# A change to a kernel

A Trainium2 kernel in raw Bass. Each change is traced through the code before it is run; then its result is given, and at the end why.

## The inputs

From the reference program:

~~~python
kernel_name = 'mk_xattn_ffn_d4_seqx_r8_d4c251'
~~~

The reference program's inputs, by name, type and shape:

~~~text
x: float32 [32, 64, 128]
ctx_768: float32 [32, 64, 96]
mask_BxS_bf1: bool [32, 64]
mask_BxS2_bf1: bool [32, 64]
L0_xattn_Wq: float32 [128, 128]
L0_xattn_bq: float32 [128]
L0_xattn_Wk: float32 [96, 128]
L0_xattn_bk: float32 [128]
L0_xattn_Wv: float32 [96, 128]
L0_xattn_bv: float32 [128]
L0_xattn_Wo: float32 [128, 128]
L0_xattn_bo: float32 [128]
L0_ffn_w1: float32 [512, 128]
L0_ffn_conv_w: float32 [512, 1, 3]
L0_ffn_conv_b: float32 [512]
L0_ffn_w2: float32 [128, 512]
L1_xattn_Wq: float32 [128, 128]
L1_xattn_Wk: float32 [96, 128]
L1_xattn_Wv: float32 [96, 128]
L1_xattn_W_film_in: float32 [128, 256]
L1_xattn_b_film_in: float32 [256]
L1_xattn_W_film_out: float32 [128, 256]
L1_xattn_b_film_out: float32 [256]
L1_xattn_g_norm_in: float32 [128]
L1_xattn_b_norm_in: float32 [128]
L1_xattn_g_norm_out: float32 [128]
L1_xattn_b_norm_out: float32 [128]
L1_xattn_g_ffn: float32 [128]
L1_xattn_b_ffn: float32 [128]
L1_xattn_W1: float32 [128, 512]
L1_xattn_b1: float32 [512]
L1_xattn_W2: float32 [512, 128]
L1_xattn_b2: float32 [128]
L1_xattn_log_dt: float32 [128]
L1_xattn_A_re: float32 [128, 64]
L1_xattn_A_im: float32 [128, 64]
L1_xattn_C_re: float32 [128, 64]
L1_xattn_C_im: float32 [128, 64]
L1_xattn_D_skip: float32 [128]
L1_xattn_mod_gate: float32 []
L1_ffn_gate_w: float32 [128, 8]
L1_ffn_w1: float32 [8, 128, 512]
L1_ffn_b1: float32 [8, 512]
L1_ffn_w2: float32 [8, 512, 128]
L1_ffn_b2: float32 [8, 128]
L2_xattn_W_d2v: float32 [128, 96]
L2_xattn_b_d2v: float32 [128]
L2_xattn_W_img: float32 [128, 128]
L2_xattn_b_img: float32 [128]
L2_xattn_W_txt: float32 [128, 128]
L2_xattn_b_txt: float32 [128]
L2_xattn_W_att0: float32 [64, 128]
L2_xattn_b_att0: float32 [64]
L2_xattn_W_att1: float32 [64, 128]
L2_xattn_b_att1: float32 [64]
L2_xattn_W_f1: float32 [512, 256]
L2_xattn_b_f1: float32 [512]
L2_xattn_W_f2: float32 [128, 512]
L2_xattn_b_f2: float32 [128]
L2_ffn_w_gate: int32 [384, 128]
L2_ffn_w_up: int32 [384, 128]
L2_ffn_w_down: int32 [128, 384]
L3_xattn_w_q: float32 [128, 1024]
L3_xattn_w_k: float32 [96, 1024]
L3_xattn_w_v: float32 [96, 1024]
L3_xattn_w_o: float32 [1024, 128]
L3_xattn_b_o: float32 [128]
L3_ffn_gate_w: float32 [512, 128]
L3_ffn_up_w: float32 [512, 128]
L3_ffn_down_w: float32 [128, 512]
L3_ffn_s_in: float32 [1]
L3_ffn_s_in_down: float32 [1]
~~~

## The kernel

This version passes the check below. Parts that the changes do not touch are left out, as marked.

~~~python
from contextlib import ExitStack
import concourse.bass as bass
from concourse import mybir
import numpy as np
F32 = mybir.dt.float32
BF16 = mybir.dt.bfloat16
I32 = mybir.dt.int32
U8 = mybir.dt.uint8
ALU = mybir.AluOpType
ACT = mybir.ActivationFunctionType
AX = mybir.AxisListType
P = 128
B, S, D, DC = 32, 64, 128, 96
N = B * S
NT = N // P
CH = 512
NC = N // CH
TC = CH // P
EPS = 1e-5
ROUND = 1.5 * 2.0 ** 23
def columns(*parts):
    out, at = {}, 0
# ... lines 23 to 44 left out
class Steps:
    def __init__(self, eng, sem, base=0):
        self.eng, self.sem, self.base, self.n = eng, sem, base, 0
    def done(self, ins):
        ins.then_inc(self.sem, 1)
        self.n += 1
        self.eng.wait_ge(self.sem, self.base + self.n)
class Stream:
    def __init__(self, sb, name):
        self.data = sb(name, [P, NT, D])
        self.mv = sb(name + "_mean_var", [P, NT, 2])
        self.rstd = sb(name + "_rstd", [P, NT])
class Core:
    def __init__(self, nc, ctx, dram):
# ... lines 59 to 61 left out
        self.ctxT = self.sb("ctxT", [DC + 1, N])
# ... lines 63 to 71 left out
        self.rows = self.sb("bias_rows", [1, NROWS])
# ... lines 73 to 84 left out
        self.pack = {k: self.sb(f"params_{k}", [P, n], I32 if k == "l2f" else F32) for k, (_, n) in PACKS.items()}
        self.x_loaded = [self.sem(f"x_loaded{c}") for c in range(NC)]
        self.ctx_loaded = self.sem("ctx_loaded")
# ... lines 88 to 92 left out
        self.pack_loaded = {k: self.sem(f"params_loaded_{k}") for k in PACKS}
    def sb(self, name, shape, dt=F32):
# ... lines 95 to 100 stand in the diff
    def row(self, name):
        a, b = ROWS[name]
        return self.rows[0:1, a:b]
class Scratch:
    def __init__(self, core, stage):
        self.core, self.stage, self.stack, self.sems = core, stage, ExitStack(), []
# ... lines 107 to 113 left out
    def sb(self, name, shape, dt=F32):
        return self.stack.enter_context(self.core.nc.sbuf_tensor(f"{self.stage}_{name}", shape, dt))
    def ps(self, name, shape, dt=F32):
        bank = 2048 // (2 if dt == BF16 else 4)
        n = int(np.prod(shape[1:]))
        flat = self.stack.enter_context(self.core.nc.psum_tensor(f"{self.stage}_{name}", [P, -(-n // bank) * bank], dt))
        view = flat[0:shape[0], 0:n]
        if len(shape) == 2:
            return view
        axes = "abcd"[:len(shape) - 1]
        return view.rearrange(f"p ({' '.join(axes)}) -> p {' '.join(axes)}", **dict(zip(axes, shape[1:])))
# ... lines 125 to 127 left out
    def sems_of(self, names):
        return [self.sem(n) for n in names.split()]
def has(i, ahead, n):
    return not isinstance(i, int) or 0 <= i + ahead < n
def peeled(eng, n, body, last=1):
# ... lines 133 to 139 left out
def stage_load(core):
    nc, d = core.nc, core.dram
    with Scratch(core, "load") as s:
        stats, stats_ready = s.sb("stats", [P, NT, 6]), s.sem("stats_ready")
        with nc.Block() as block:
            @block.sync
            def _(sp):
                for c in range(NC):
                    at = slice(c * TC, (c + 1) * TC)
# ... lines 149 to 185 left out
        sp.dma_start(tile[:], d["rows"][0, a:b].partition_broadcast(P)).then_inc(core.out_bias_loaded, 16)
# ... lines 187 to 195 left out
    for half in range(2):
# ... lines 197 to 199 left out
    def __init__(self, s, name):
        self.s, self.name = s, name
    def sb(self, name, *a):
        return self.s.sb(f"{self.name}_{name}", *a)
    def sem(self, name):
        return self.s.sem(f"{self.name}_{name}")
    def sems_of(self, names):
        return [self.sem(n) for n in names.split()]
class Normed:
    def __init__(self, core, s, tiles=TC, stream=None):
        self.stream, self.tiles = stream or core.stream, tiles
        self.xn = s.sb("xn_" + self.stream.data.name, [P, tiles, D])
# ... lines 212 to 219 left out
    def __init__(self, core, s, free, tiles=TC, stream=None):
        self.stream, self.tiles, self.free = stream or core.stream, tiles, free
        s = Named(s, self.stream.data.name)
        self.xn = s.sb("xn", [P, tiles, D])
        self.minus = s.sb("minus_mean_rstd", [P, NT])
        self.minus_ready, self.xn_ready = s.sem("minus_mean_rstd_ready"), s.sem("xn_ready")
# ... lines 226 to 241 left out
    def __init__(self, core, s, sem, stream=None, tiles=1):
        self.stream, self.sem, self.tiles = stream or core.stream, sem, tiles
        s = Named(s, self.stream.data.name)
        self.stats, self.mv = s.sb("new_stats", [P, tiles, 6]), s.sb("new_mv", [P, tiles, 2])
        self.carrier = s.sb("carrier", [P, 1])
# ... lines 247 to 263 left out
def token_rstd(core, s, stream=None):
# ... lines 265 to 276 left out
def stage_l0_xattn(core, s4d):
    nc = core.nc
    H, DH = 16, 8
    J = H // 2
# ... lines 281 to 284 left out
    with Scratch(core, "l0x") as s:
# ... lines 286 to 292 left out
        E = [s.sb(f"E{u}", [P, H, S]) for u in range(2)]
# ... lines 294 to 300 left out
        inv = s.sb("inv", [P, P])
        oT = s.sb("oT", [P, P])
# ... lines 303 to 308 left out
        p_v = s.ps("p_v", [P, 2, J * DH])
        p_o = s.ps("p_o", [P, 2, P])
# ... lines 311 to 317 left out
        wv = core.value_weights[:].rearrange("p (a n) -> p a n", a=2)
# ... lines 319 to 388 left out
                def output(t):
                    pe.wait_ge(oT_ready, t + 1)
                    if t:
                        pe.wait_ge(x_done, t)
                    pe.matmul(p_out[:], oT[:], w("Wo"), start=True, stop=True).then_inc(y_done, 1)
# ... lines 394 to 433 left out
                def output(t):
                    dve.wait_ge(xb_ready, t + 1)
                    dve.wait_ge(y_done, t + 1)
                    dve.tensor_tensor(core.x[:, t, :], xb[t % 2][:], p_out[:], ALU.add).then_inc(x_done, 1)
# ... lines 438 to 483 left out
                def exps(t):
                    act.wait_ge(shifted, t + 1)
                    act.activation(E[t % 2][:], E[t % 2][:], ACT.Relu, scale=-1.0).then_inc(capped, 1)
                    act.wait_ge(capped, t + 1)
                    act.activation(E[t % 2][:], E[t % 2][:], ACT.Exp, scale=-SCALE).then_inc(exp_done, 1)
                def values(t):
                    act.wait_ge(v_done, t + 1)
                    if t:
                        act.wait_ge(pv_done, t)
                    for a in range(2):
                        rows = slice(a * S, (a + 1) * S)
                        act.copy(cells(t, rows)[:, :, :, a * DH:(a + 1) * DH],
                                 p_v[rows, :, :].rearrange("p b (j d) -> p b j d", d=DH)).then_inc(v_ready, 1)
                def probs(t):
                    act.wait_ge(turned, t + 1)
                    for half in range(2):
                        js = slice(half * J // 2, (half + 1) * J // 2)
                        act.copy(PT[:, js, :], p_probsT[:, js, :]).then_inc(PT_ready, 1)
# ... lines 502 to 569 left out
        self.core, NS = core, self.NS
# ... lines 571 to 590 left out
        v, w, st = self.v, self.w, Steps(dve, self.vector_steps)
# ... lines 592 to 596 left out
        dve.tensor_scalar(v["inv"], v["inv"], 2.0, None, ALU.mult).then_inc(self.inv_ready, 1)
        self.vector_done = st.n
    def angle_on_vector(self, dve):
        v, w, st = self.v, self.w, Steps(dve, self.vector_steps, self.vector_done)
# ... lines 601 to 609 left out
        st = Steps(pool, self.pool_steps)
# ... lines 611 to 625 left out
        st = Steps(pool, self.pool_steps, self.pool_done)
# ... lines 627 to 637 left out
        st = Steps(pool, self.pool_steps, self.pool_done)
# ... lines 639 to 704 left out
        peak, inv, up, deq1 = (s.sb(n, [P, TC]) for n in ("peak", "inv", "up", "deq1"))
# ... lines 706 to 716 left out
        hq = s.sb("hq", [P, K, CH], BF16)
# ... lines 718 to 947 left out
def stage_l1_attention(core, film_ctxT, mod, film, toeplitz, lags):
    nc = core.nc
    H, DH, TOPK = 4, 32, 32
# ... lines 951 to 960 left out
        score, left, E, probs = (s.sb(n, [P, H, S]) for n in ("score", "left", "E", "probs"))
        best = s.sb("best", [P, ROUNDS, H, 8])
        total, inv = s.sb("total", [P, H]), s.sb("inv", [P, H])
# ... lines 964 to 968 left out
        p_v, p_at = p_weigh[:, 0:D], p_weigh[:, D:D + S]
# ... lines 970 to 1006 left out
                def values(t):
                    if has(t, -1):
                        pe.wait_ge(AT_ready, t)
                        pe.wait_ge(v_ready, t)
                    pe.matmul(p_v, core.ctxT[0:DC, bass.ts(t, P)], w("Wv", DC), start=True, stop=True)
# ... lines 1012 to 1180 left out
        self.core, self.film_ctxT, self.mod = core, film_ctxT, mod
# ... lines 1182 to 1192 left out
        core, w, c = self.core, self.w, self.columns
# ... lines 1194 to 1226 left out
        for half, (a, b) in enumerate(((0, 4), (4, 6))):
            act.wait_ge(self.spread_done, half + 1)
            act.copy(self.spread[:, a:b, :].rearrange("p n d -> p (n d)"), p_film[:, 0:(b - a) * D]).then_inc(self.spread_ready, 1)
    def on_tensor(self, pe, p_film, t):
        if t == 0:
            pe.wait_ge(self.weights_ready, 4)
        if t:
            pe.wait_ge(self.by_token_ready, t)
        pe.wait_ge(self.c_ready, t + 1)
        pe.matmul(p_film[:, 0:2 * D], self.film_ctxT[:, t * P:(t + 1) * P], self.weights[:].rearrange("p n d -> p (n d)"),
                  start=True, stop=True).then_inc(self.film_done, 1)
    def on_scalar(self, act, p_film, t):
        if t:
            act.wait_ge(self.modulated, 3 * t)
        act.wait_ge(self.film_done, t + 1)
        act.copy(self.by_token.rearrange("p n d -> p (n d)"), p_film[:, 0:2 * D]).then_inc(self.by_token_ready, 1)
# ... lines 1243 to 1253 left out
    def __init__(self, core, sb, sem):
        self.matrix = sb("toeplitz", [P, S, D])
        self.lags = core.nc.dram_tensor("s4d_lags", (2 * S, D), F32, kind="Internal").ap()
        self.turned, self.lags_ready, self.lags_written = (sem("toeplitz_" + n) for n in ("turned", "lags_ready", "lags_written"))
        self.loaded = [sem(f"toeplitz_loaded{g}") for g in range(self.GROUPS)]
# ... lines 1259 to 1265 left out
def stage_l1_mix(core, film, toeplitz, text):
# ... lines 1267 to 1269 left out
    BLOCK = PER // NC
    with Scratch(core, "l1m") as s:
        scale_out, z = s.sb("scale_out", [P, NT, D]), text.data
        spent = film.film_ctxT[:, 0:BLOCK * P].rearrange("p (i h n) -> p i h n", i=BLOCK, h=2)
# ... lines 1274 to 1278 left out
        minus_ready, film_done, out_ready, z_ready, z_offset, blanked, conv_done, lines_ready, turned, scaled_ready, stored, stats_ready = s.sems_of(
            "minus_ready film_done out_ready z_ready z_offset blanked conv_done lines_ready turned scaled_ready stored stats_ready")
# ... lines 1281 to 1387 left out
        gain, bias, inner = (s.sb(n, [P, D]) for n in ("gain", "bias", "inner_bias"))
# ... lines 1389 to 1393 left out
        x_turned, hT_ready, h_done, g_ready, y_done, stored, rows_done, rows_ready, offset_added, inner_added, centered = s.sems_of(
            "x_turned hT_ready h_done g_ready y_done stored rows_done rows_ready offset_added inner_added centered")
# ... lines 1396 to 1398 left out
        level2 = TernaryWeights(core, s, s.ps("bank", [P, CH]))
# ... lines 1400 to 1515 left out
        sb = lambda name, shape: stack.enter_context(nc.sbuf_tensor(f"l1_{name}", shape, F32))
# ... lines 1517 to 1529 left out
        self.core, self.E = core, E
        self.lower, self.before = sb("lower", [P, P]), sb("before", [P, NT, E])
# ... lines 1532 to 1543 left out
        core, E = self.core, self.E
# ... lines 1545 to 1552 left out
    def on_tensor(self, pe):
        core = self.core
        pe.wait_ge(self.drawn, 1)
        pe.matmul(self.p_count[:, 0:40], core.ones[:], self.lower[:, 0:40], start=True, stop=True)
        pe.matmul(self.p_count[:, 40:41], self.lower[:], core.ones[:, 0:1], start=True, stop=True).then_inc(self.counted, 1)
    def on_vector(self, dve):
        core, E = self.core, self.E
# ... lines 1560 to 1578 left out
def stage_l1_experts(core, moe, images):
    nc = core.nc
    E, K, J = 8, 4, moe.TILES
# ... lines 1582 to 1585 left out
    with ExitStack() as stack:
        def kept(name, shape, dt=F32):
            return stack.enter_context(nc.sbuf_tensor(f"l1g_{name}", shape, dt))
        rows = kept("rows", [P, NT, 2, moe.WIDTH])
# ... lines 1590 to 1934 left out
    def __init__(self, core, s, bank):
        self.core, self.bank, s = core, bank, Named(s, "ternary")
        self.w = lambda name: core.w("l2x", name)
        self.sums, self.over, self.under = (s.sb(n, [P, 7]) for n in ("sums", "over", "under"))
        self.negative = s.sb("negative", [P, 1024])
        self.sums_ready, self.sums_done, self.sums_read, self.rows_done, self.steps = (
            s.sem(n) for n in ("sums_ready", "sums_done", "sums_read", "rows_done", "steps"))
    def on_tensor(self, pe, slot):
        core = self.core
# ... lines 1944 to 1958 left out
        core = self.core
# ... lines 1960 to 1965 left out
        st = self.st
# ... lines 1967 to 1987 left out
    def __init__(self, core, s, bank=None, peaks=None):
        self.core = core
        self.peaks = s.sb("peaks", [P, P]) if peaks is None else peaks
        self.one = s.sb("peak", [1, 1])
        bank = s.ps("p_peaks", [P, CH]) if bank is None else bank
        self.p_row, self.p_all = bank[:, 0:P], bank[:, P:P + 1]
        self.peaks_ready, self.row_done, self.one_ready, self.all_done = s.sems_of("peaks_ready row_done one_ready all_done")
    def on_tensor(self, pe, n):
        core = self.core
        pe.wait_ge(self.peaks_ready, n + 1)
        pe.transpose(self.p_row[:], self.peaks[:], core.ident[:]).then_inc(self.row_done, 1)
        pe.wait_ge(self.one_ready, n + 1)
        pe.matmul(self.p_all[:], core.ones_row[:], self.one[:], start=True, stop=True).then_inc(self.all_done, 1)
# ... lines 2001 to 2006 left out
class Images:
    def __init__(self, core, sb):
        self.core = core
        self.w = lambda name, rows=P: core.w("l2x", name, rows)
        names = ("ctx", "vis", "img", "x", "cat", "h")
        self.avg, self.imgq = sb("avg", [P, B]), sb("imgq", [P, N], BF16)
        self.scale, self.inv = ({n: sb(f"{kind}_{n}", [P, 1]) for n in names} for kind in ("scale", "inv"))
        self.deq = {n: sb(f"deq_{n}", [P, 1]) for n in ("vis", "img", "txt", "att0", "att1", "f1", "f2")}
# ... lines 2015 to 2047 left out
    def on_scalar(self, act, part):
        which, done, ready, out, bias = ((("vis", self.vis_done, self.vis_ready, self.vis, "b_d2v"),
                                          ("img", self.img_done, self.img_ready, self.img, "b_img"))[part])
# ... lines 2051 to 2060 left out
    def on_vector(self, dve, part):
        core, gs, wmean, deq = self.core, self.gs, self.core.ternary_mean, self.deq
# ... lines 2063 to 2078 left out
        if part == 2:
# ... lines 2080 to 2089 left out
            for a, n in (("att0", ATT0), ("att1", ATT1)):
# ... lines 2091 to 2096 stand in the diff
    with ExitStack() as stack:
        def kept(name, shape, dt=F32):
            return stack.enter_context(nc.sbuf_tensor(f"l2k_{name}", shape, dt))
        wmean, wq, dup, bias_rows = core.ternary_mean, core.ternary, core.ternary_twice, core.l2_bias_rows
        avg, imgq, scale, inv, deq = images.avg, images.imgq, images.scale, images.inv, images.deq
        fusedT = kept("fusedT", [P, N])
        attention = ExitStack()
        def brief(name, shape, dt=F32):
            return attention.enter_context(nc.sbuf_tensor(f"l2k_{name}", shape, dt))
        xqT = brief("xqT", [P, N], BF16)
        k_all = [brief(f"k{a}", [P, N]) for a in range(2)]
        with Scratch(core, "l2a") as s:
            on_act_rstd, on_dve_rstd = token_rstd(core, s)
            gs = GlobalScale(core, s)
            mid = s.sb("mid", [P, N])
            xn, xq = s.sb("xn", [P, NT, D]), s.sb("xq", [P, NT, D], BF16)
# ... lines 2113 to 2118 stand in the diff
                @block.tensor
                def _(pe):
                    def keys(n):
# ... lines 2122 to 2124 left out
                        pe.matmul(p_mm[n % 2][:], dup[a][:].rearrange("p a n -> p (a n)"), imgq[:, c * CH:(c + 1) * CH],
# ... lines 2126 to 2132 stand in the diff
                            last = pe.transpose(p_t[half][:, i, :], xq[:, half * 8 + i, :], core.ident_bf[:])
                        last.then_inc(x_turned, 1)
                @block.scalar
                def _(act):
                    on_act_rstd(act)
                    for n in range(2 * NC):
                        a, c = divmod(n, NC)
# ... lines 2140 to 2145 stand in the diff
                            .then_inc(xqT_ready, 1)
# ... lines 2147 to 2150 left out
                def _(dve):
# ... lines 2152 to 2171 left out
                    for half in range(2):
                        at = slice(half * 8, (half + 1) * 8)
                        rows = lambda tile: tile[:, at, :].rearrange("p t d -> p (t d)")
                        st.done(dve.tensor_scalar(mid[:, half * 1024:(half + 1) * 1024], rows(xn), inv["x"][:, 0:1], ROUND, ALU.mult, ALU.add))
                        dve.tensor_scalar(rows(xq), mid[:, half * 1024:(half + 1) * 1024], ROUND, None, ALU.subtract).then_inc(xq_ready, 1)
                    st.done(dve.tensor_scalar(deq["txt"][:], scale["x"][:], wmean[:, TXT:TXT + 1], None, ALU.mult))
        SCALE = D ** -0.5
        PAIR = 2
        with Scratch(core, "l2b") as s:
            F = s.sb("F", [P, N])
            ktok = [s.sb(f"ktok{u}", [P, TC, D]) for u in range(PAIR)]
            sh = [s.sb(f"shifted{u}", [P, TC, S]) for u in range(PAIR)]
# ... lines 2184 to 2191 stand in the diff
                "ET_ready o_done F_ready zeroed")
            both = range(PAIR)
            def steps(body):
                for pair in range(NC // PAIR):
                    for a in range(2):
                        body(pair, a, lambda u, pair=pair, a=a: (2 * pair + a) * PAIR + u, lambda u, pair=pair: pair * PAIR + u)
            def tile(c, i):
                return slice(c * CH + i * P, c * CH + (i + 1) * P)
            with nc.Block() as block:
                @block.tensor
                def _(pe):
# ... lines 2203 to 2212 left out
                    def body(pair, a, number, chunk):
                        if a == 0:
                            for u in both:
                                if pair:
                                    pe.wait_ge(k_ready, number(u) + 1 - PAIR)
# ... lines 2218 to 2220 left out
                        for u in both:
                            if a == 1:
                                pe.wait_ge(F_ready, number(u) + 1 - PAIR)
                            for i in range(TC):
                                for b in range(2):
                                    at = slice(chunk(u) * CH + i * P + b * S, chunk(u) * CH + i * P + (b + 1) * S)
                                    last = pe.matmul(p_s[u][b * S:(b + 1) * S, i, :], F[:, at], k_all[a][:, at], start=True, stop=True)
# ... lines 2228 to 2233 stand in the diff
                                last = pe.transpose(p_e[u][:, i, :], E[u][:, i, :, :].rearrange("p b k -> p (b k)"), core.ident[:])
                            last.then_inc(E_turned, 1)
                        for u in both:
# ... lines 2237 to 2243 left out
                def _(act):
                    def body(pair, a, number, chunk):
                        if a == 0:
                            for u in both:
# ... lines 2248 to 2256 stand in the diff
                    steps(body)
                @block.gpsimd
                def _(pool):
                    for u in both:
                        pool.memset(E[u][:], 0.0).then_inc(zeroed, 1)
                @block.vector
                def _(dve):
# ... lines 2264 to 2270 left out
                    def body(pair, a, number, chunk):
# ... lines 2272 to 2291 left out
                        for u in both:
                            dve.wait_ge(o_done, number(u) + 1)
                            at = slice(chunk(u) * CH, (chunk(u) + 1) * CH)
# ... lines 2295 to 2297 left out
                        if a == 0:
                            keys(1, lambda u: number(u) + PAIR)
                    dve.wait_ge(zeroed, PAIR)
                    steps(body)
        attention.close()
# ... lines 2303 to 2315 stand in the diff
            f1 = wq[F1][:].rearrange("p (k n) -> p k n", k=2)
            f2 = wq[F2][:].rearrange("p (k n) -> p k n", k=K)
# ... lines 2318 to 2324 stand in the diff
                            if c:
                                pe.wait_ge(h_ready, (c - 1) * K + k + 1)
# ... lines 2327 to 2333 stand in the diff
                            pe.wait_ge(stored, (c - 1) * STORE_STEPS + 1)
                        for i in range(TC):
                            for k in range(K):
# ... lines 2337 to 2352 stand in the diff
                    def with_bias(c):
                        if has(c, -1, NC):
                            pool.wait_ge(stored, (c - 1) * STORE_STEPS + 1)
                        pool.tensor_tensor(xb[:], core.x[:, bass.ts(c, TC), :], wide(bias_rows[2][:].unsqueeze(1), [P, TC, D]), ALU.add)\
                            .then_inc(xb_ready, 1)
# ... lines 2358 to 2361 left out
                def _(dve):
                    st = Steps(dve, steps_sem)
                    dve.wait_ge(zeroed, 1)
                    st.done(dve.tensor_reduce(pk[:, 0:1], fusedT[:], AX.X, ALU.max, apply_absolute_value=True))
                    st.done(dve.tensor_reduce(pk[:, 1:2], avg[:], AX.X, ALU.max, apply_absolute_value=True))
                    dve.tensor_tensor(gs.peaks[:, 0:1], pk[:, 0:1], pk[:, 1:2], ALU.max).then_inc(gs.peaks_ready, 1)
                    gs.on_vector(dve, st, 0, scale["cat"][:], inv["cat"][:])
# ... lines 2369 to 2376 stand in the diff
                    st.done(last)
# ... lines 2378 to 2380 left out
                    def hidden(c):
                        if has(c, -1, NC):
                            dve.wait_ge(hq_ready, c)
                        dve.tensor_scalar(hr[:], h[:, :, bass.ts(c, CH)], inv["h"][:, 0:1], ROUND, ALU.mult, ALU.add).then_inc(hr_ready, 1)
                        if has(c, -1, NC):
                            dve.wait_ge(y_done, c)
# ... lines 2387 to 2396 left out
def stage_l2_ffn(core):
    nc = core.nc
    F, K = 384, 3
    with Scratch(core, "l2f") as s:
# ... lines 2401 to 2407 left out
        w_ready, xn_ready, x_turned, xnT_ready, gate_done, g_ready, up_done, h_ready, y_done, stored = s.sems_of(
# ... lines 2409 to 2472 left out
def stage_l3_xattn(core, xq):
    nc = core.nc
    H, DH = 16, 64
    J = H // 2
    HALF = J // 2
    SCALE = DH ** -0.5
    w = lambda name, rows=P: core.w("l3x", name, rows)
    with Scratch(core, "l3x") as s:
        on_act_rstd, on_dve_rstd = token_rstd(core, s)
        xn, xnT = s.sb("xn", [P, D]), s.sb("xnT", [P, P])
        qT = s.sb("qT", [P, J, P])
# ... lines 2484 to 2490 stand in the diff
        stats = s.sb("stats", [P, NT, 6])
        p_qk = s.ps("p_qk", [P, J, P])
        p_s = s.ps("p_s", [P, 2, J, S])
# ... lines 2494 to 2505 stand in the diff
            @block.tensor
            def _(pe):
                pe.wait_ge(core.pack_loaded["l3x"], 16)
                pe.wait_ge(core.swapped_wo_loaded, 32)
                pe.wait_ge(core.ctx_loaded, 16)
# ... lines 2511 to 2528 left out
                def scores(t):
# ... lines 2530 to 2532 left out
                    for j in range(J):
                        for a in range(2):
                            rows = slice(a * DH, (a + 1) * DH)
                            for b in range(2):
# ... lines 2537 to 2550 stand in the diff
                        pe.wait_ge(xnT_ready, t + 3)
                    for half in (1, 0):
                        if half == 0 and t:
                            pe.wait_ge(x_done, t)
                        for j in range(half * HALF, (half + 1) * HALF):
# ... lines 2556 to 2568 stand in the diff
                    pe.wait_ge(oT_ready, t + 1)
                    for j in range(J):
                        for b in range(2):
                            last = pe.matmul(p_t[b * S:(b + 1) * S, 0, :], oT[:, b, j, :], wo[b][:, j * D:(j + 1) * D],
                                             start=(j == 0), stop=(j == J - 1))
                    last.then_inc(y_done, 1)
# ... lines 2575 to 2577 left out
                scores(0)
                turn_input(1)
                keys(1)
# ... lines 2581 to 2593 stand in the diff
                    heads(t)
                output(NT - 1)
            @block.scalar
            def _(act):
                on_act_rstd(act)
                def inputs(t):
# ... lines 2600 to 2602 left out
                    act.copy(xnT[:], p_t[:, HALF, :]).then_inc(xnT_ready, 1)
                def keys(t):
                    for half in range(2):
                        js = slice(half * HALF, (half + 1) * HALF)
                        act.wait_ge(k_done, 2 * t + 1 + half)
                        act.copy(kT[t % 2][:, js, :], p_qk[:, js, :]).then_inc(kT_ready, 1)
                def queries(t):
                    if t:
                        act.wait_ge(s_done, t)
                    for half in range(2):
                        js = slice(half * HALF, (half + 1) * HALF)
                        act.wait_ge(q_done, 2 * t + 1 + half)
                        act.copy(qT[:, js, :], p_qk[:, js, :]).then_inc(qT_ready, 1)
# ... lines 2616 to 2629 stand in the diff
                inputs(1)
                keys(1)
                exps(0)
# ... lines 2633 to 2646 stand in the diff
                def normalized(t):
                    pool.wait_ge(inv_ready, t + 1)
                    if t:
                        pool.wait_ge(turned, 2 * t)
                    pool.tensor_tensor(Pn[:], E[:], wide(inv[:].rearrange("p a j -> p j a").unsqueeze(3), [P, J, 2, S]), ALU.mult)\
                        .then_inc(probs_ready, 1)
                def with_bias(t):
                    if t:
                        pool.wait_ge(x_done, t)
                    pool.tensor_tensor(xb[:], core.x[:, t, :], core.out_bias["l3_bo"][:], ALU.add).then_inc(xb_ready, 1)
# ... lines 2657 to 2663 left out
            def _(dve):
# ... lines 2665 to 2681 left out
                def totals(t):
                    dve.wait_ge(exp_done, t + 1)
                    dve.tensor_reduce(total[:], E[:].rearrange("p j a k -> p a j k"), AX.X, ALU.add).then_inc(total_ready, 1)
                    dve.wait_ge(total_ready, t + 1)
                    dve.reciprocal(inv[:], total[:]).then_inc(inv_ready, 1)
                def probs(t):
                    dve.wait_ge(turned, 2 * t + 1)
# ... lines 2689 to 2699 stand in the diff
                    dve.tensor_tensor(core.x[:, t, :], xb[:], p_t[:, 0, :], ALU.add).then_inc(x_done, 1)
                def stats_of(t):
                    dve.wait_ge(x_done, t + 1)
# ... lines 2703 to 2706 left out
                def rounded_input(t):
# ... lines 2708 to 2718 left out
                    if part == 3:
                        ahead.spread(dve, c)
# ... lines 2721 to 2723 left out
                shift(0)
# ... lines 2725 to 2740 stand in the diff
                        normed(t + 3)
                    if t:
                        moments(t - 1)
# ... lines 2744 to 2750 stand in the diff
                moments(NT - 1)
FP8_MAX, FP4_MAX = 448.0, 6.0
BLOCK = 16
# ... lines 2754 to 2756 left out
class Fp4:
    def __init__(self, s, name, n):
        self.nb = n // BLOCK
        self.amax, self.power, self.sc8, self.inv = (s.sb(f"{name}_{x}", [P, self.nb]) for x in ("amax", "power", "sc8", "inv"))
        self.a, self.big = s.sb(f"{name}_a", [P, n]), s.sb(f"{name}_big", [P, n])
# ... lines 2762 to 2767 left out
        amax, power, sc8, inv = self.amax[:], self.power[:], self.sc8[:], self.inv[:]
        st.done(dve.tensor_reduce(amax, self.blocks(x), AX.X, ALU.max, apply_absolute_value=True))
# ... lines 2770 to 2774 left out
        amax, power, sc8, inv = self.amax[:], self.power[:], self.sc8[:], self.inv[:]
# ... lines 2776 to 2784 left out
    def power_of(self, dve, st):
        a, big = self.a[:], self.big[:]
# ... lines 2787 to 2793 left out
class Fp4Weights:
    NAMES = ("gate", "up", "down")
    K = 4
    def __init__(self, core, s, bank):
        self.core, self.bank, s = core, bank, Named(s, "fp4w")
# ... lines 2799 to 2811 left out
    def on_tensor(self, pe, slot):
        core = self.core
        if slot == 1:
            pe.wait_ge(self.peaks_ready, 3)
            pe.transpose(self.bank[:, 0:P], self.peaks[:], core.ident[:]).then_inc(self.peak_done, 1)
        if slot == 2:
            pe.wait_ge(self.row_ready, 1)
            pe.matmul(self.bank[:, 0:3], self.row[:], core.ident[0:3, 0:3], start=True, stop=True).then_inc(self.all_done, 1)
# ... lines 2820 to 2825 left out
        core, NAMES, sw, alpha = self.core, self.NAMES, self.core.fp4_scale, self.core.fp4_alpha
# ... lines 2827 to 2833 left out
        st = self.st
# ... lines 2835 to 2850 left out
        x, gscale, st = self.w(self.NAMES[n]), self.core.fp4_scale[:, n:n + 1], self.st
# ... lines 2852 to 2866 left out
    def __init__(self, s, name, n, small=None):
# ... lines 2868 to 2871 left out
        self.step, self.sc8, self.inv = (s.sb(f"{name}_{x}", [P, self.nb]) for x in ("step", "sc8", "inv"))
# ... lines 2873 to 2925 left out
    def __init__(self, core, s, chunks):
        self.core, self.first = core, chunks[0]
        self.x = core.stream
        self.fx = Fp4Blocks(s, "x", CH)
        self.xn = s.sb("x_xn", [P, TC, D])
        self.v, self.y, self.half = (s.sb(f"x_{n}", [P, TC]) for n in ("var", "root", "half"))
        self.root_steps, self.xn_ready, self.xq_ready = s.sem("x_root_steps"), s.sem("x_xn_ready"), s.sem("x_xq_ready")
# ... lines 2933 to 2968 left out
def stage_l3_ffn(core, out_dram, written, xq):
# ... lines 2970 to 2973 left out
    HALF = TC // 2
    PAIRS = 2 * NC
    with Scratch(core, "l3fb") as s:
# ... lines 2977 to 2989 left out
        with nc.Block() as block:
# ... lines 2991 to 3080 left out
            def _(dve):
# ... lines 3082 to 3096 left out
                def output(c):
                    dve.wait_ge(y_done, 2 * c + 2)
                    for i in range(TC):
                        t = c * TC + i
                        dve.scalar_tensor_tensor(core.x[:, t, :], p_y[:, i, :], alpha[:, 2:3], core.x[:, t, :], ALU.mult, ALU.add)\
                            .then_inc(stored, 1)
# ... lines 3103 to 3130 left out
def build_program(nc, dram, out):
    with ExitStack() as ctx:
# ... lines 3133 to 3135 left out
        with ExitStack() as held:
# ... lines 3137 to 3149 stand in the diff
        stage_l3_ffn(core, out, written, xq)
def slabs(W, k):
    return W.reshape(k, P, W.shape[1]).transpose(1, 0, 2).reshape(P, k * W.shape[1])
# ... lines 3153 to 3203 left out
def kernel(**inputs):
# ... lines 3205 to 3208 left out
    dram = {name[3:]: nc.dram_tensor(name, a.shape, mybir.dt.from_np(a.dtype), kind="ExternalInput").ap()
# ... lines 3210 to 3214 left out
~~~

## The check

Each version is built for the chip and then run in the instruction-level simulator with its race detector on. The run must end, and the outputs must be finite and agree with the reference within bounds. A version can fail by a data race, a semaphore race, a deadlock, NaN or inf, wrong values, a read of memory that it has not written, or a refusal by the build. The simulator fills memory that was never written with NaN and refuses most reads of bytes that still belong to an earlier tile.

## Change 1, to the kernel above

~~~diff
--- before.py
+++ after.py
@@ -95,6 +95,10 @@
         return self.ctx.enter_context(self.nc.sbuf_tensor(name, shape, dt))
     def sem(self, name):
         return self.ctx.enter_context(self.nc.semaphore(name))
+    def hold_last_values(self):
+        spent = [self.pack[k][:, at:at + 2 * CH] for k, n in (("l1w1", 4), ("l1w2", 4), ("l1x", 1), ("l0f", 1))
+                 for at in range(0, n * 2 * CH, 2 * CH)]
+        self.last_values = spent + [self.sb(f"last_values{t}", [P, 2 * CH])[:] for t in range(len(spent), NT)]
     def w(self, pack, name, rows=P):
         a, b = PACKS[pack][0][name]
         return self.pack[pack][0:rows, a:b]
@@ -2091,6 +2095,35 @@
                 self.st.done(dve.tensor_scalar(deq[a][:], self.scale["img"][:], wmean[:, n:n + 1], None, ALU.mult))
             self.whole(dve, self.imgq[:], self.img, self.mid, self.inv["img"][:, 0:1]).then_inc(self.imgq_ready, 1)
             dve.wait_ge(self.imgq_ready, 1)
+class ValuesAhead:
+    def __init__(self, core, s, banks, tiles):
+        self.core, self.banks = core, banks
+        self.units = [(t, b) for t in tiles for b in range(2)]
+        self.next_made, self.next_kept = 0, 0
+        self.made, self.kept = s.sems_of("values_made values_kept")
+    def on_tensor(self, pe, count):
+        core = self.core
+        wv = core.w("l3x", "Wv", DC).rearrange("p (a n) -> p a n", a=2)
+        for n in range(self.next_made, self.next_made + count):
+            t, b = self.units[n]
+            if n == 0:
+                pe.wait_ge(core.pack_loaded["l3x"], 16)
+                pe.wait_ge(core.ctx_loaded, 16)
+            if n >= len(self.banks):
+                pe.wait_ge(self.kept, n - len(self.banks) + 1)
+            for a in range(2):
+                last = pe.matmul(self.banks[n % len(self.banks)][a * S:(a + 1) * S, :],
+                                 core.ctxT[0:DC, t * P + b * S:t * P + (b + 1) * S], wv[:, a, :], start=True, stop=True)
+            last.then_inc(self.made, 1)
+        self.next_made += count
+    def on_scalar(self, act, count):
+        for n in range(self.next_kept, self.next_kept + count):
+            t, b = self.units[n]
+            act.wait_ge(self.made, n + 1)
+            act.copy(self.core.last_values[t][:, b * CH:(b + 1) * CH], self.banks[n % len(self.banks)]).then_inc(self.kept, 1)
+        self.next_kept += count
+        if self.next_kept == len(self.units):
+            act.wait_ge(self.kept, self.next_kept)
 def stage_l2_xattn(core, images):
     nc = core.nc
     w = lambda name, rows=P: core.w("l2x", name, rows)
@@ -2113,6 +2146,7 @@
             chunk_peaks = s.sb("chunk_peaks", [P, NC])
             p_mm = [s.ps(f"p_mm{a}", [P, CH]) for a in range(2)]
             p_t = [s.ps(f"p_t{a}", [P, 8, P], BF16) for a in range(2)]
+            ahead = ValuesAhead(core, s, [s.ps(f"p_v{a}", [P, CH]) for a in range(2)], range(0, 2))
             steps_sem, xn_ready, k_done, k_ready, xq_ready, x_turned, xqT_ready, zeroed = s.sems_of(
                 "steps xn_ready k_done k_ready xq_ready x_turned xqT_ready zeroed")
             with nc.Block() as block:
@@ -2126,7 +2160,9 @@
                                   start=True, stop=True).then_inc(k_done, 1)
                     for n in range(2 * NC):
                         keys(n)
+                    ahead.on_tensor(pe, 2)
                     gs.on_tensor(pe, 0)
+                    ahead.on_tensor(pe, 2)
                     for half in range(2):
                         pe.wait_ge(xq_ready, half + 1)
                         for i in range(8):
@@ -2140,6 +2176,7 @@
                         act.wait_ge(k_done, n + 1)
                         act.activation(k_all[a][:, c * CH:(c + 1) * CH], p_mm[n % 2][:], ACT.Identity, bias=w(f"b_att{a}"),
                                        scale=deq[f"att{a}"][:, 0:1]).then_inc(k_ready, 1)
+                    ahead.on_scalar(act, 4)
                     for half in range(2):
                         act.wait_ge(x_turned, half + 1)
                         act.copy(xqT[:, half * 1024:(half + 1) * 1024], p_t[half][:].rearrange("p i n -> p (i n)"))\
@@ -2184,8 +2221,10 @@
             E = [s.sb(f"E{u}", [P, TC, 2, S]) for u in range(PAIR)]
             ET = [s.sb(f"ET{u}", [P, TC, P]) for u in range(PAIR)]
             top, total, norm_ = ([s.sb(f"{n}{u}", [P, TC]) for u in range(PAIR)] for n in ("top", "total", "norm"))
-            p_f, p_s, p_e, p_o = ([s.ps(f"{n}{u}", [P, TC, m]) for u in range(PAIR)]
-                                  for n, m in (("p_fk", P), ("p_s", S), ("p_e", P), ("p_o", P)))
+            p_f, p_e, p_o = ([s.ps(f"{n}{u}", [P, TC, P]) for u in range(PAIR)] for n in ("p_fk", "p_e", "p_o"))
+            p_both = s.ps("p_s", [P, PAIR, TC, S])
+            p_s = [p_both[:, u, :, :] for u in range(PAIR)]
+            ahead = ValuesAhead(core, s, [s.ps("p_v", [P, CH])], range(2, 6))
             (f_done, q_ready, k_done, k_ready, s_done, top_ready, shifted, exp_done, total_ready, norm_ready, E_ready, E_turned,
              ET_ready, o_done, F_ready, zeroed) = s.sems_of(
                 "f_done q_ready k_done k_ready s_done top_ready shifted exp_done total_ready norm_ready E_ready E_turned "
@@ -2228,6 +2267,7 @@
                             last.then_inc(s_done, 1)
                         if a == 0:
                             keys(1, lambda u: number(u) + PAIR, chunk)
+                        ahead.on_tensor(pe, 2)
                         for u in both:
                             pe.wait_ge(E_ready, 2 * number(u) + 2)
                             for i in range(TC):
@@ -2248,9 +2288,11 @@
                                 act.wait_ge(f_done, chunk(u) + 1)
                                 act.activation(F[:, chunk(u) * CH:(chunk(u) + 1) * CH], p_f[u][:].rearrange("p i n -> p (i n)"), ACT.Identity,
                                                bias=w("b_txt"), scale=deq["txt"][:, 0:1]).then_inc(q_ready, 1)
+                        ahead.on_scalar(act, a)
                         for u in both:
                             act.wait_ge(shifted, number(u) + 1)
                             act.activation(sh[u][:], sh[u][:], ACT.Exp, scale=SCALE).then_inc(exp_done, 1)
+                        ahead.on_scalar(act, 2 - a)
                         for u in both:
                             act.wait_ge(E_turned, number(u) + 1)
                             act.copy(ET[u][:], p_e[u][:]).then_inc(ET_ready, 1)
@@ -2303,13 +2345,14 @@
         K = 4
         with Scratch(core, "l2c") as s:
             gs = GlobalScale(core, s)
-            big = s.sb("big", [P, N])
-            fq, avgq, avgt = s.sb("fq", [P, N], BF16), s.sb("avgq", [P, B], BF16), s.sb("avgt", [P, B])
+            avgq, avgt = s.sb("avgq", [P, B], BF16), s.sb("avgt", [P, B])
             pk = s.sb("pk", [P, NC])
             h = s.sb("h", [P, K, N])
             hr, hq = s.sb("hr", [P, K, CH]), s.sb("hq", [P, K, CH], BF16)
+            big, fq = (tile[:].rearrange("p k n -> p (k n)") for tile in (hr, hq))
             xb = s.sb("xb", [P, TC, D])
             p_h, p_y = s.ps("p_h", [P, K, CH]), s.ps("p_y", [P, TC, D])
+            ahead = ValuesAhead(core, s, [s.ps(f"p_v{a}", [P, CH]) for a in range(2)], range(6, NT))
             steps_sem, zeroed, fq_ready, deq_ready, h_done, h_ready, hr_ready, hq_ready, xb_ready, y_done, stored = s.sems_of(
                 "steps zeroed fq_ready deq_ready h_done h_ready hr_ready hq_ready xb_ready y_done stored")
             store = TileStore(core, s, stored, tiles=TC)
@@ -2318,7 +2361,9 @@
             with nc.Block() as block:
                 @block.tensor
                 def _(pe):
+                    ahead.on_tensor(pe, 4)
                     gs.on_tensor(pe, 0)
+                    ahead.on_tensor(pe, 4)
                     pe.wait_ge(fq_ready, 1)
                     for c in range(NC):
                         for k in range(K):
@@ -2327,7 +2372,9 @@
                             pe.matmul(p_h[:, k, :], f1[:, 0, k * P:(k + 1) * P], fq[:, c * CH:(c + 1) * CH], start=True, stop=False)
                             pe.matmul(p_h[:, k, :].rearrange("p (b n) -> p b n", n=S), f1[:, 1, k * P:(k + 1) * P],
                                       wide(avgq[:, c * 8:(c + 1) * 8].unsqueeze(2), [P, 8, S]), start=False, stop=True).then_inc(h_done, 1)
+                    ahead.on_tensor(pe, 4)
                     gs.on_tensor(pe, 1)
+                    ahead.on_tensor(pe, 2)
                     def down(c):
                         pe.wait_ge(hq_ready, c + 1)
                         if has(c, -1, NC):
@@ -2337,16 +2384,19 @@
                                 last = pe.matmul(p_y[:, i, :], hq[:, k, i * P:(i + 1) * P], f2[:, k, :], start=(k == 0), stop=(k == K - 1))
                         last.then_inc(y_done, 1)
                     down(0)
-                    with pe.Fori(1, NC) as c:
+                    for c in range(1, NC):
+                        ahead.on_tensor(pe, 2)
                         down(c)
                 @block.scalar
                 def _(act):
+                    ahead.on_scalar(act, 8)
                     act.wait_ge(deq_ready, 1)
                     for c in range(NC):
                         for k in range(K):
                             act.wait_ge(h_done, c * K + k + 1)
                             act.activation(h[:, k, c * CH:(c + 1) * CH], p_h[:, k, :], ACT.Relu, bias=w("b_f1")[:, k:k + 1],
                                            scale=deq["f1"][:, 0:1]).then_inc(h_ready, 1)
+                    ahead.on_scalar(act, 12)
                 @block.gpsimd
                 def _(pool):
                     pool.memset(gs.peaks[:], 0.0).then_inc(zeroed, 1)
@@ -2369,8 +2419,8 @@
                     dve.tensor_scalar(deq["f1"][:], scale["cat"][:], wmean[:, F1:F1 + 1], None, ALU.mult).then_inc(deq_ready, 1)
                     st.done(dve.tensor_scalar(avgt[:], avg[:], inv["cat"][:, 0:1], ROUND, ALU.mult, ALU.add))
                     st.done(dve.tensor_scalar(avgq[:], avgt[:], ROUND, None, ALU.subtract))
-                    st.done(dve.tensor_scalar(big[:], fusedT[:], inv["cat"][:, 0:1], ROUND, ALU.mult, ALU.add))
-                    dve.tensor_scalar(fq[:], big[:], ROUND, None, ALU.subtract).then_inc(fq_ready, 1)
+                    st.done(dve.tensor_scalar(big, fusedT[:], inv["cat"][:, 0:1], ROUND, ALU.mult, ALU.add))
+                    dve.tensor_scalar(fq, big, ROUND, None, ALU.subtract).then_inc(fq_ready, 1)
                     for c in range(NC):
                         dve.wait_ge(h_ready, (c + 1) * K)
                         last = dve.tensor_reduce(pk[:, c:c + 1], h[:, :, c * CH:(c + 1) * CH], AX.XY, ALU.max)
@@ -2484,7 +2534,6 @@
         kT = [s.sb(f"kT{u}", [P, J, P]) for u in range(2)]
         E, Pn = s.sb("E", [P, J, 2, S]), s.sb("probs", [P, J, 2, S])
         top, total, inv = (s.sb(n, [P, 2, J]) for n in ("top", "total", "inv"))
-        v = s.sb("v", [P, 2, J, DH])
         PT = s.sb("PT", [P, J, P])
         oT = s.sb("oT", [P, 2, J, S])
         xb = s.sb("xb", [P, D])
@@ -2494,12 +2543,12 @@
         p_t = s.ps("p_t", [P, J, P])
         p_o = s.ps("p_o", [P, 2, J, S])
         (xn_ready, xn_turned, xnT_ready, k_done, kT_ready, q_done, qT_ready, s_done, top_ready, shifted, exp_done, inv_ready,
-         total_ready, probs_ready, v_done, v_ready, turned, PT_ready, pv_done, oT_ready, y_done, xb_ready, x_done,
+         total_ready, probs_ready, turned, PT_ready, pv_done, oT_ready, y_done, xb_ready, x_done,
          stats_ready, moved) = s.sems_of(
             "xn_ready xn_turned xnT_ready k_done kT_ready q_done qT_ready s_done top_ready shifted exp_done inv_ready "
-            "total_ready probs_ready v_done v_ready turned PT_ready pv_done oT_ready y_done xb_ready x_done "
+            "total_ready probs_ready turned PT_ready pv_done oT_ready y_done xb_ready x_done "
             "stats_ready moved")
-        wv = w("Wv", DC).rearrange("p (a n) -> p a n", a=2)
+        v = [tile.rearrange("p (b j d) -> p b j d", b=2, j=J) for tile in core.last_values]
         ahead = LastInput(core, s, range(NC - 1))
         wo = [w("Wo"), core.swapped_wo[:]]
         with nc.Block() as block:
@@ -2537,14 +2586,6 @@
                                 last = pe.matmul(p_s[b * S:(b + 1) * S, a, j, :], qT[rows, j, b * S:(b + 1) * S],
                                                  kT[t % 2][rows, j, b * S:(b + 1) * S], start=True, stop=True)
                     last.then_inc(s_done, 1)
-                def values(t):
-                    if t:
-                        pe.wait_ge(oT_ready, t)
-                    for b in range(2):
-                        for a in range(2):
-                            last = pe.matmul(p_o[a * S:(a + 1) * S, b, :, :], core.ctxT[0:DC, t * P + b * S:t * P + (b + 1) * S],
-                                             wv[:, a, :], start=True, stop=True)
-                    last.then_inc(v_done, 1)
                 def turn_probs(t):
                     pe.wait_ge(probs_ready, t + 1)
                     if t + 2 < NT:
@@ -2556,13 +2597,14 @@
                             last = pe.transpose(p_t[:, j, :], Pn[:, j, :, :].rearrange("p a k -> p (a k)"), core.ident[:])
                         last.then_inc(turned, 1)
                 def heads(t):
-                    pe.wait_ge(v_ready, t + 1)
+                    if t:
+                        pe.wait_ge(oT_ready, t)
                     pe.wait_ge(PT_ready, 2 * t + 2)
                     for j in range(J):
                         for b in range(2):
                             for a in range(2):
                                 rows, half = slice(a * S, (a + 1) * S), a ^ b
-                                last = pe.matmul(p_o[half * S:(half + 1) * S, b, j, :], v[rows, b, j, :],
+                                last = pe.matmul(p_o[half * S:(half + 1) * S, b, j, :], v[t][rows, b, j, :],
                                                  PT[rows, j, b * S:(b + 1) * S], start=True, stop=True)
                     last.then_inc(pv_done, 1)
                 def output(t):
@@ -2581,13 +2623,12 @@
                 for t in range(NT):
                     if t + 1 < NT:
                         queries(t + 1)
-                    values(t)
-                    if t + 1 < NT:
-                        scores(t + 1)
                     if t + 2 < NT:
                         turn_input(t + 2)
                     if t:
                         output(t - 1)
+                    if t + 1 < NT:
+                        scores(t + 1)
                     turn_probs(t)
                     if t + 2 < NT:
                         keys(t + 2)
@@ -2616,14 +2657,14 @@
                 def exps(t):
                     act.wait_ge(shifted, 2 * t + 2)
                     act.activation(E[:], E[:], ACT.Exp, scale=SCALE).then_inc(exp_done, 1)
-                def values(t):
-                    act.wait_ge(v_done, t + 1)
-                    if t:
-                        act.wait_ge(pv_done, t)
-                    act.copy(v[:], p_o[:]).then_inc(v_ready, 1)
                 def probs(t):
                     act.wait_ge(turned, 2 * t + 2)
                     act.copy(PT[:, 0:HALF, :], p_t[:, 0:HALF, :]).then_inc(PT_ready, 1)
+                def heads(t):
+                    act.wait_ge(pv_done, t + 1)
+                    if t:
+                        act.wait_ge(y_done, t)
+                    act.copy(oT[:], p_o[:]).then_inc(oT_ready, 1)
                 keys(0)
                 inputs(0)
                 queries(0)
@@ -2633,14 +2674,14 @@
                 for t in range(NT):
                     if t + 1 < NT:
                         queries(t + 1)
-                    values(t)
                     if t + 2 < NT:
                         inputs(t + 2)
-                    if t + 1 < NT:
-                        exps(t + 1)
                     probs(t)
                     if t + 2 < NT:
                         keys(t + 2)
+                    if t + 1 < NT:
+                        exps(t + 1)
+                    heads(t)
             @block.gpsimd
             def _(pool):
                 pool.wait_ge(core.out_bias_loaded, 16 * len(core.out_bias))
@@ -2689,11 +2730,6 @@
                     if t:
                         dve.wait_ge(pv_done, t)
                     dve.tensor_copy(PT[:, HALF:J, :], p_t[:, HALF:J, :]).then_inc(PT_ready, 1)
-                def heads(t):
-                    dve.wait_ge(pv_done, t + 1)
-                    if t:
-                        dve.wait_ge(y_done, t)
-                    dve.tensor_copy(oT[:], p_o[:]).then_inc(oT_ready, 1)
                 def output(t):
                     dve.wait_ge(xb_ready, t + 1)
                     dve.wait_ge(y_done, t + 1)
@@ -2725,16 +2761,15 @@
                 normed(2)
                 totals(0)
                 for t in range(NT):
-                    if t:
-                        heads(t - 1)
                     if t > TC:
                         rounded_input(t)
+                    if t:
+                        output(t - 1)
                     if t + 1 < NT:
                         maximum(t + 1)
+                    probs(t)
+                    if t + 1 < NT:
                         shift(t + 1)
-                    if t:
-                        output(t - 1)
-                    probs(t)
                     if t:
                         stats_of(t - 1)
                     if t + 3 < NT:
@@ -2744,7 +2779,6 @@
                     if t + 1 < NT:
                         totals(t + 1)
                 rounded_input(NT)
-                heads(NT - 1)
                 ahead.finish(dve, NC - 2, xq)
                 output(NT - 1)
                 stats_of(NT - 1)
@@ -3137,13 +3171,13 @@
             s4d = S4dKernel(core, lambda name, shape, dt=F32: held.enter_context(nc.sbuf_tensor(name, shape, dt)))
             stage_l0_xattn(core, s4d)
             stage_l0_ffn(core, s4d)
-        with ExitStack() as held:
-            images = Images(core, lambda name, shape, dt=F32: held.enter_context(nc.sbuf_tensor(f"l2k_{name}", shape, dt)))
-            with ExitStack() as inner:
-                moe = Dispatch(core, lambda name, shape, dt=F32: inner.enter_context(nc.sbuf_tensor(f"moe_{name}", shape, dt)))
-                stage_l1_xattn(core, moe)
-                stage_l1_experts(core, moe, images)
-            stage_l2_xattn(core, images)
+        images = Images(core, lambda name, shape, dt=F32: core.sb(f"l2k_{name}", shape, dt))
+        with ExitStack() as inner:
+            moe = Dispatch(core, lambda name, shape, dt=F32: inner.enter_context(nc.sbuf_tensor(f"moe_{name}", shape, dt)))
+            stage_l1_xattn(core, moe)
+            stage_l1_experts(core, moe, images)
+        core.hold_last_values()
+        stage_l2_xattn(core, images)
         stage_l2_ffn(core)
         xq = [core.sb(f"l3_xq{c}", [P, CH], BF16) for c in range(NC)]
         stage_l3_xattn(core, xq)
~~~

### Trace

1. Hunks in order.
- `hold_last_values`: 16 tiles of `[P, 1024]`, ten cut from packs l1w1, l1w2, l1x, l0f and six new (24 KiB per partition).
- `ValuesAhead`: PE makes value units, ACT keeps them; semaphores `values_made`, `values_kept`.
- l2a: two banks `p_v0`, `p_v1`, tiles 0-1.
- l2b: `p_s0` and `p_s1` become halves of `p_both`; one bank `p_v`, tiles 2-5.
- l2c: `big`, `fq` become views of `hr`, `hq`; two `p_v` banks, tiles 6-15; PE's `Fori` becomes a Python loop.
- l3x: `v` comes from `last_values`; `values` removed; `heads` copy moves from DVE to ACT; loops reordered.
- `build_program`: `images` lives in the core.

2. Unit counts. l2a: `range(0, 2)` gives 4 units; PE makes 2+2, ACT keeps 4. l2b: 8 units; PE makes 2 in each of 4 bodies; ACT keeps 0+2 for a=0 and 1+1 for a=1, so 8. l2c: 20 units; PE 4+4+4+2 and 3 trips of 2 make 20; ACT 8+12. All match.

3. Can the waits lock? l2b has one bank, so unit 1 waits `kept` 1. In body a=0 PE issues unit 0 after the scores; ACT does both exps and then keeps units 0 and 1; PE then reaches E_ready. In a=1 unit 2 waits `kept` 2, ACT keeps it before the exps, and unit 3 waits `kept` 3. In the last body unit 7 waits `kept` 7, which ACT's first copy of that body gives. l2c: unit 8 waits `kept` 7, met by the first 8 copies; unit 10 waits 9, which ACT gives after its h loop, whose h_done increments PE has already issued. No cycle. Where the l3x load is issued is left out.

4. Operands of the new work. `ctxT[0:DC, 64 columns]` against `wv[:, a, :]` (512 columns) writes 64 partitions by 512 fp32, one bank, from partition 0 or 64. ACT copies PSUM to SBUF fp32. `tile.rearrange("p (b j d) -> ...")` gives 2·8·64 = 1024, with b in the upper 512, as `b * CH` wrote it. Every `last_values[t]` is written for t = 0..15 before l3. Pack widths are left out, so the slice bounds and the SBUF total cannot be formed.

5. PSUM totals. l2a: gs 1, p_mm 2, p_t 2, p_v 2 = 7. l2b: p_f 2, p_e 2, p_o 2, p_both 1, p_v 1 = 8. l2c: gs 1, p_h 4, p_y 1, p_v 2 = 8. All fit in 8 banks.

6. l2c aliasing. `hr` has 4·512 = 2048 fp32, as `big`; `hq` matches `fq`. Could `hidden(0)` overwrite `fq` while PE still reads it? DVE first runs `dve.wait_ge(h_ready, (c + 1) * K)` up to 16; each h_ready follows ACT's wait on h_done, which follows PE's reads. Those lines order the reuse, and they order `big` too through fq_ready.

7. l3x, removed waits. `values` on PE carried `oT_ready >= t`; PE `heads` now has it. ACT `values` carried `pv_done >= t`, which protected PT before `probs(t)`; ACT `heads(t-1)` now waits `pv_done >= t` before `probs(t)`. DVE `probs` keeps its own wait. oT reuse is closed by `act.wait_ge(y_done, t)` in `heads`.

8. l3x order. t=0: PE scores(1), turn_probs(0); DVE maximum(1), probs(0), shift(1); ACT probs(0), keys(2), exps(1), heads(0). exps(1) needs shifted 4, given by shift(1) after turned 1; PE heads(0) needs PT_ready 2 from DVE and ACT probs; ACT heads(0) then gives oT_ready 1. t=1: PE output(0) takes oT_ready 1, DVE output(0) gives x_done 1, then turn_probs(1) passes. t=15: output(15) follows the loop after ACT heads(15). No cycle in the printed waits. In p_t, output uses bank 0 while inputs uses plane HALF in bank 1.

9. The merged score bank. `p_both = s.ps("p_s", [P, PAIR, TC, S])` holds 2·4·64 = 512 fp32 = 2048 bytes: exactly one bank. u=0 occupies bytes 0-1023 and u=1 bytes 1024-2047, on all four quadrants. Formerly each `p_s[u]` was rounded up to its own bank. Is there now a cross-engine meeting in that bank?

10. First trip, pair 0, a=0. PE writes 8 matmuls into `p_s[0]`, then `last.then_inc(s_done, 1)` inside `for u in both`, so s_done = 1. It goes on to u=1 at once: the only printed wait in that loop is under `if a == 1`. The 8 matmuls into `p_s[1]` write the same bank and quadrants. A DVE read of `p_s[0]` released by s_done 1 is ordered after u=0's matmuls only. The Trainium skill's PSUM page says a TensorE write and a VectorE read in one bank and quadrant at once raise a collision even at disjoint columns, and that guarding goes by bank.

11. Does a line hold DVE until s_done = 2? The score reads stand in omitted lines 2272-2291, which the diff does not touch. Those lines were written for two separate banks, and s_done counts per u, as top, shifted, exp_done and o_done do; the printed DVE wait has the form `dve.wait_ge(o_done, number(u) + 1)`. A read of u=0 under number(0)+1 = 1 overlaps PE's writes of u=1. No hunk adds a wait for both halves on DVE, and none on PE before u=1.

12. Middle trip, pair 0, a=1: PE waits F_ready 1 for u=0 and 2 for u=1, both of which the preceding body's DVE output gives. They do not depend on DVE reading the new `p_s[0]`, so the same gap remains. Last trip, pair 1, a=1: the numbers are 6 and 7, the same pattern. Elsewhere the kernel guards shared banks: l1's `values` waits AT_ready although p_at lies in other columns.

13. Forecast. Counts, aliasing and the l3 reordering close on their lines; pack widths and SBUF space stay open. The leading fault is the shared score bank: PE writing the second half while DVE reads the first, with no printed order between them. It is expected to surface as a PSUM bank conflict, unless the omitted DVE lines already wait for both scores.

Verdict before the run: it fails with a data race (chance of passing: 37 in 100).

### Result

The version failed with a data race.

~~~text
PsumBankConflict: PSUM bank conflict (core 0): DVE READ(l2b_p_s) and the earlier PE WRITE(l2b_p_s) both use PSUM bank 6, partitions 0-31, and nothing orders them: the earlier instruction is PE instruction #2182 and engine DVE is only synchronized with PE instructions through #2175.
Prior Instruction I-10624 :  PE Matmult out=[dt.float32@l2b_p_s_set+448:[[512, 64], [1, 64]]] in=[dt.float32@l2k_k0_set+896:[[2048, 128], [1, 64]], dt.float32@l2b_F_set+896:[[2048, 128], [1, 64]]] start_tensor_calc=True stop_tensor_calc=True tile_size=(128, 64) tile_position=(0, 0) 
Current Instruction I-10896 : DVE TensorReduce wait:S[l2b_s_done]>=1 out=[dt.float32@l2b_top0_set:[[4, 128], [1, 4]]] in=[dt.float32@l2b_p_s_set:[[512, 128], [64, 4], [1, 64]]] op=AluOpType.max axis=AxisListType.X  update:S[l2b_top_ready]++1
~~~

## Trying a fix

Steps 9 to 11 found this fault. DVE's TensorReduce on `p_s[0]` waits only for l2b_s_done >= 1, hence PE through #2175; Matmult #2182, at offset 448, writes `p_s[1]` in bank 6. The repair makes DVE wait for both scores, since all eight banks are taken.

~~~diff
--- before.py
+++ after.py
@@ -2341,5 +2341,8 @@
                             keys(1, lambda u: number(u) + PAIR)
                     dve.wait_ge(zeroed, PAIR)
-                    steps(body)
+                    def scored(pair, a, number, chunk):
+                        dve.wait_ge(s_done, number(PAIR - 1) + 1)
+                        body(pair, a, number, chunk)
+                    steps(scored)
         attention.close()
         K = 4
~~~

Every DVE body now starts after s_done reaches 2, 4, 6 or 8, so both halves are written before either is read. PE reaches the next scores only after E_ready for both chunks. Its printed waits before the scores need k_ready and F_ready of the preceding body only, so a deadlock is unlikely, though left-out waits could differ. The message comes from l2b; the new l2c and l3x orders have not been reached and could hide a second fault. Chance of passing: 77 in 100.

The patched version passed the check.

The run confirms that waiting for both scores closes the race and that no wait locks, in l2c and l3x too; the patched version was not run on a chip. The patch cures the fault and keeps the change. It gives up DVE's read of u=0 while PE writes u=1, and holds back any left-out DVE work that stands earlier in the body. The forecast rightly left the deadlock question to those lines.

## Why change 1 failed

The Trainium skill's PSUM page gives the rule: accesses of two engines are kept apart by bank and quadrant, not by column. Before the change each `p_s[u]` was rounded up to a bank of its own, so a count of `s_done` per u was enough. A chip would be harmed when the accesses overlap: the same page reports an error and wrong reads. This kernel on a chip: not run.

The trace in hindsight. The forecast was right. Steps 9 to 11 decided it: one 2048-byte bank, a count of `s_done` per u, and no wait on PE before u=1. Step 11 rested on left-out DVE lines and argued from the form of neighbouring waits; the message settles that doubt. Its bank 6 agrees with step 5's total, with two banks each for `p_f`, `p_e` and `p_o` before it. Step 12's later trips are not named by the message and stay likely; the patched version waits in every trip. The pack widths and SBUF space left open in step 4 did not stop the build, and the patched version keeps that layout. Its pass also bears out the counts and the l3 order of steps 2, 3, 6, 7 and 8.

To carry over. When a change packs two separately signalled PSUM tiles into one bank on shared quadrants, check that each engine's reads and writes of one tile are ordered with another engine's reads and writes of the other tile too, because engines collide by bank and quadrant, not by column.
